# A change to a kernel

A Trainium2 kernel in raw Bass for eight cores. Each change is traced through the code before it is run; then its result is given, and at the end why.

## The inputs

From the reference program:

~~~python
kernel_name = 'mk_macaron_d1_jaxref_r2_fcdcc5'
_drawn_inputs = setup_inputs
def setup_inputs(seed: int=0):
    np.random.seed(seed)
    _w = jnp.asarray
    def _L0_attn_setup():
        import jax, jax.numpy as jnp
        import numpy as np
        import math
        B, T, D, H = (2, 1024, 512, 16)
        DH = D // H
        def _rope_tensor(t, dh):
            pos = jnp.arange(t, dtype=jnp.float32)
            angles = pos[:, None] / 10000.0 ** (jnp.arange(0, dh, 2, dtype=jnp.float32) / dh)
            rope = jnp.stack([jnp.cos(angles), jnp.sin(angles)], axis=-1).reshape(t, dh)
            return rope
        def _rotate(x):
            return jnp.stack([-x[..., 1::2], x[..., 0::2]], axis=-1).reshape(x.shape)
        key = jax.random.key(seed)
        k1, k2, k3 = jax.random.split(key, 3)
        x = jax.random.normal(k1, (B, T, D), dtype=jnp.float32)
        Wqkv = jax.random.normal(k2, (3 * D, D), dtype=jnp.float32) * 0.02
        bqkv = jnp.zeros((3 * D,), dtype=jnp.float32)
        Wproj = jax.random.normal(k3, (D, D), dtype=jnp.float32) * 0.02
        bproj = jnp.zeros((D,), dtype=jnp.float32)
        return {'x': x, 'Wqkv': Wqkv, 'bqkv': bqkv, 'Wproj': Wproj, 'bproj': bproj}
    _L0_attn_in = _L0_attn_setup()
    def _L0_ffn_setup():
        import jax, jax.numpy as jnp
        import numpy as np
        D_MODEL = 512
        M = 64
        INNER = 16
        key = jax.random.key(seed)
        ks = jax.random.split(key, 9)
        def init(k, shape, fan_in):
            bound = 1.0 / np.sqrt(fan_in)
            return jax.random.uniform(k, shape, jnp.float32, -bound, bound)
        x = jax.random.normal(ks[0], (16, 2048, D_MODEL), dtype=jnp.float32)
        Win = init(ks[1], (D_MODEL, M), D_MODEL)
        bin_ = init(ks[2], (M,), D_MODEL)
        W1 = init(ks[3], (M, INNER), 1)
        b1 = init(ks[4], (M, INNER), 1)
        W2 = init(ks[5], (M, INNER), INNER)
        b2 = init(ks[6], (M,), INNER)
        Wout = init(ks[7], (M, D_MODEL), M)
        bout = init(ks[8], (D_MODEL,), M)
        return {'x': x, 'Win': Win, 'bin_': bin_, 'W1': W1, 'b1': b1, 'W2': W2, 'b2': b2, 'Wout': Wout, 'bout': bout}
    _L0_ffn_in = _L0_ffn_setup()
    _d = {'L0_attn_x': _L0_attn_in['x'], 'L0_attn_Wqkv': _L0_attn_in['Wqkv'], 'L0_attn_bqkv': _L0_attn_in['bqkv'], 'L0_attn_Wproj': _L0_attn_in['Wproj'], 'L0_attn_bproj': _L0_attn_in['bproj'], 'L0_ffn_Win': _L0_ffn_in['Win'], 'L0_ffn_bin_': _L0_ffn_in['bin_'], 'L0_ffn_W1': _L0_ffn_in['W1'], 'L0_ffn_b1': _L0_ffn_in['b1'], 'L0_ffn_W2': _L0_ffn_in['W2'], 'L0_ffn_b2': _L0_ffn_in['b2'], 'L0_ffn_Wout': _L0_ffn_in['Wout'], 'L0_ffn_bout': _L0_ffn_in['bout']}
    _x0 = _d['L0_attn_x']
    _d['L0_attn_x'] = jax.random.normal(jax.random.fold_in(jax.random.key(seed), 1), (4, 2048, 512), dtype=_x0.dtype)
    del _x0
    return _d
def setup_inputs(seed=0):
    import zlib
    import numpy as np
    out = dict(_drawn_inputs(seed))
    spreads = {'L0_attn_bqkv': (0.0, 0.1), 'L0_attn_bproj': (0.0, 0.1)}
    factors = {'L0_ffn_bin_': 8.0}
    for name, (base, spread) in spreads.items():
        noise = np.random.default_rng([zlib.crc32(name.encode()), seed]).standard_normal(out[name].shape)
        drawn = base * np.exp(spread * noise) if base else spread * noise
        out[name] = jnp.asarray(drawn.astype(out[name].dtype))
    for name, factor in factors.items():
        out[name] = (out[name] * factor).astype(out[name].dtype)
    return out
~~~

## The kernel

This version passes the check below. Parts that the changes do not touch are left out, as marked.

~~~python
from contextlib import ExitStack
import numpy as np
import concourse.bass as bass
from concourse import mybir
F32 = mybir.dt.float32
F32R = mybir.dt.float32r
BF16 = mybir.dt.bfloat16
ALU = mybir.AluOpType
ACT = mybir.ActivationFunctionType
AX_X = mybir.AxisListType.X
P = 128
B, S, D, H = 4, 2048, 512, 16
DH = D // H
CORES = 8
PARTNERS = CORES // B
M, INNER = 64, 16
KC = D // P
GT = 4
GTOK = GT * P
# ... lines 20 to 24 left out
NE = M * INNER // P
# ... lines 26 to 34 left out
TURNED = [(j, half) for j in range(GT) for half in range(2) if half == 1 or j in OWN_TILES]
# ... lines 36 to 39 left out
T_USES = [("turn", n, kc) for n in range(2) for kc in range(KC)]
F_USES = [("s",)] + [("hidden", j) for j in range(NE)] + [("inner",)] + [("ffn", j) for j in range(GT)]
Q_USES = [("qkv", j, n) for j in range(GT) for n in range(2) if n > 0 or j in OWN_TILES] + [
    ("qkv", j, 2) for j in range(GT)]
WISH = (6, 6, 0, 6, 0)
class FirstClock:
# ... lines 46 to 49 left out
        self.banks = {k: [0.0, 0.0] for k in "tfqr"}
        self.uses = dict.fromkeys("tfqr", 0)
        self.done = {}
    def hold(self, engine, ready, time):
        self.now[engine] = max(self.now[engine], ready) + time
        return self.now[engine] + self.HOP
    def bank(self, kind):
        return {"turn": "t", "qkv": "q", "turn_qk": "r"}.get(kind, "f")
    def needs(self, g, x):
        kind, *n = x
        at = {"s": [(g, *T_USES[KC - 1])], "hidden": [(g, "s")], "inner": [(g, "hidden", NE - 1)],
              "ffn": [(g, "inner"), (g - 1, "stats", 1)],
              "qkv": [(g, *T_USES[-1])]}.get(kind, [])
        if kind == "stats":
            at = [(g, "ffn", GT - 1)] if n == [1] else [(g - 2, "norm", 1)]
        elif kind == "norm":
            at = [(g, "stats", *n), (g - 1, "turn", n[0], KC - 1)]
        elif kind == "turn":
            at = [(g, "norm", n[0]), (g - 1, *(Q_USES[-1] if n[0] == 1 else F_USES[0]))]
        elif kind == "qkv" and n[1] < 2:
            at = at + [(g - 1, "rope", n[0])]
        elif kind == "rope":
            at = [(g, "qkv", n[0], 1)]
        elif kind == "turn_qk":
            at = [(g, "rope", TURNED[n[0]][0])]
        ready = max([self.done.get(y, 1e9) for y in at if y[0] >= 0], default=0.0)
# ... lines 76 to 81 left out
    def take(self, g, x):
        kind, *n = x
        if kind in self.TENSOR:
            b = self.bank(kind)
            slot = self.uses[b] % 2
            done = self.hold("pe", self.start(g, x), self.TENSOR[kind])
            self.uses[b] += 1
            if kind in ("turn", "s", "turn_qk", "hidden", "inner"):
                done = self.hold("act", done, 0.5)
            if kind not in ("hidden", "inner"):
                done = self.hold("dve", done, 1.2 if kind == "ffn" else 0.6)
            self.banks[b][slot] = done
        elif kind == "stats":
            done = self.hold("dve", self.needs(g, x), 3.6 if n == [0] else 1.6)
        elif kind == "norm":
            done = self.hold("dve", self.hold("act", self.needs(g, x), 0.4), 2.2)
        else:
            own = n[0] in OWN_TILES
            done = self.hold("dve", self.hold("pool", self.needs(g, x), 4.9 if own else 2.5), 1.1 if own else 0.6)
        self.done[g, *x] = done
def first_steps():
    clock, out = FirstClock(), []
# ... lines 104 to 119 left out
def norms_and_projections(nc, sem, small, ps, w, x_in_all, x_mid, pairs, q_t, k_t, v_all):
    steps = first_steps()
# ... lines 122 to 128 left out
    with ExitStack() as ctx:
        def sb(n, shape, dt=F32):
            return ctx.enter_context(nc.sbuf_tensor("f_" + n, shape, dt))
# ... lines 132 to 151 left out
        bias_in, masks_in, win_high, win_low = sem("bias_in"), sem("masks_in"), sem("win_high"), sem("win_low")
# ... lines 153 to 165 left out
        q_done, q_free, v_out = sem("q_done"), sem("q_free"), sem("v_out")
# ... lines 167 to 175 left out
        def wait_f_bank(eng, g, n):
            m = n - F_BANKS
            owner = f_owner[m]
            nth = f_nth[m] - (f_per[owner] if m < 0 else 0)
            eng.wait_ge(f_free[owner], g * f_per[owner] + (SLOT_CREDIT + nth))
# ... lines 181 to 183 left out
        def slot_of(g):
            return g // 2, g % 2
        def sync_part(sp, load_first_operands, load_early_operands):
# ... lines 187 to 240 left out
            def store_x(g):
                _, slot = slot_of(g)
                wait_f_taken(sp, g, ("ffn", GT - 1))
                rows = bass.ds(g * GTOK // PARTNERS, GTOK // PARTNERS)
# ... lines 245 to 288 left out
        def tensor_part(pe, beside):
# ... lines 290 to 294 left out
            def turn(g, n, kc):
# ... lines 296 to 299 left out
                for j in range(GT):
                    mm = pe.transpose(ps_t[:, use % 2, P * j:P * j + P], xn[:, n, j, P * kc:P * kc + P], ident[:, :])
                mm.then_inc(t_done, 1)
            def inputs(g):
# ... lines 304 to 307 left out
                for kc in range(KC):
                    for w_part, x_part in SPLITS:
                        mm = pe.matmul(ps_f[:, use % 2, :], win[:, w_part, kc, :], xt[:, 0, x_part, kc, :],
                                       start=kc == 0 and (w_part, x_part) == SPLITS[0],
                                       stop=kc == KC - 1 and (w_part, x_part) == SPLITS[-1])
                mm.then_inc(f_done, 1)
# ... lines 314 to 321 left out
            def inner_out(g):
# ... lines 323 to 326 left out
                for j in range(NE):
                    lane = slice(DH * (j % 4), DH * (j % 4) + DH)
                    mm = pe.matmul(ps_f[lane, use % 2, :], w2[:, j, :], hid[:, j, :], start=j < 4, stop=j >= NE - 4)
                mm.then_inc(f_done, 1)
# ... lines 331 to 337 left out
            def project(g, j, n):
# ... lines 339 to 343 left out
                for kc in range(KC):
                    for x_part, w_part in SPLITS:
                        mm = pe.matmul(ps_q[:, use % 2, :], xt[:, 1, x_part, kc, P * j:P * j + P],
# ... lines 347 to 349 left out
                mm.then_inc(q_done, 1)
            def turn_heads(g, h):
# ... lines 352 to 355 left out
                for hg in range(NHG):
                    mm = pe.transpose(ps_r[:, h % 2, P * hg:P * hg + P],
                                      turned_in[:, tile % TURNED_SLOTS, D * half + P * hg:D * half + P * hg + P],
                                      ident[:, :])
                mm.then_inc(r_done, 1)
# ... lines 361 to 423 left out
        def vector_part(dve, beside):
# ... lines 425 to 514 left out
            for n, (g, (kind, *x)) in enumerate(steps):
# ... lines 516 to 526 left out
        def heads_stored(eng, groups):
            for slot in range(PARTS_SLOTS):
                eng.wait_ge(qk_out[slot], QK_OUT_CREDIT + groups * parts_uses * 32)
        def values_stored(eng, groups):
            eng.wait_ge(v_out, V_OUT_CREDIT + 16 * groups)
# ... lines 532 to 542 left out
        def stored(eng, groups=KG):
            heads_stored(eng, groups)
            eng.wait_ge(v_out, V_OUT_CREDIT + 16 * groups)
            for slot in range(2):
                eng.wait_ge(x_out[slot], 16 * (groups // 2))
        return {"steps": steps, "sync": sync_part, "gpsimd": gpsimd_part, "tensor": tensor_part, "scalar": scalar_part,
# ... lines 549 to 555 stand in the diff
SUM_LAG = 2
PAIR = 2
NARROW = ("pv", "sum", "den")
BESIDE_COST = 0.7
ROW_SLOTS = 8
ONES_ROWS = 2
MAX_ROWS = 3 * DH + ONES_ROWS
# ... lines 563 to 566 left out
FTOK = FT * P
# ... lines 568 to 587 left out
def chunk_width(g, r, c):
    return PARTNERS * P * ((GT * g + r) % PARTNERS + 1) if c == chunks_of(g, r) - 1 else GTOK
# ... lines 590 to 593 left out
    for hg, g in UNITS:
# ... lines 595 to 598 left out
    hg, g, h, r, c = x[1:]
    return r == GT - 1 and c == chunks_of(g, r) - 1
def main_steps():
    pairs = [(hg, g, t) for hg, g in UNITS for t in tiles_of(g) if t % PAIR == 0]
    out = []
    for n in range(len(pairs) + 1):
        if n < len(pairs):
            hg, g, first = pairs[n]
            for t in range(first, first + PAIR):
                out += [("st", hg, g, t, h) for h in range(HG)]
                out += [("cut", hg, g, t)] if triangular(g, t) else []
                out += [("add", hg, g, t) for some in sum_groups(g) if t in some[1:]]
        if n > 0:
# ... lines 612 to 620 left out
            if last:
                out.append(("take", hg, g))
# ... lines 623 to 625 left out
def tensor_time(step):
    whole = {"st": 0.23, "pv": 0.88, "den": 0.86, "sum": 0.86}.get(step[0], 0.0)
    return whole * (GTOK - first_query(*step[2:4])) / GTOK if whole else 0.0
def attention(nc, sem, steps, before, consts, ps, w, pairs, q_t, k_t, v_all, yt_all, memory):
    count, nth = {}, {}
    for x in steps:
        kind = adder(*x[1:3]) if x[0] == "add" else {"chunk": "top", "rows": "top"}.get(x[0])
        for k in (x[0], kind):
# ... lines 634 to 640 stand in the diff
    groups = [(x[1], x[2], x[3]) for x in steps if x[0] == "sum"]
    group_order = sorted(groups, key=lambda x: tile_at[x])
    slot_of_group = {x: n % SUM_SLOTS for n, x in enumerate(group_order)}
    assert groups == group_order
    unit_at = {u: n for n, u in enumerate(UNITS)}
    row_order = [x[1:] for x in steps if x[0] == "negate"]
    row_slot = {x: n % ROW_SLOTS for n, x in enumerate(row_order)}
    den_first, den_last, sums_before = {}, {}, {}
    n_sums = 0
    for x in steps:
# ... lines 651 to 654 left out
        elif x[0] == "take":
            sums_before[x] = n_sums
    q_sb, k_sb, v_sb, probs, sums, y_den = (memory[n] for n in ("q_sb", "k_sb", "v_sb", "probs", "sums", "y_den"))
# ... lines 658 to 663 left out
    scored, max_free, rows_taken = sem("scored"), sem("max_free"), sem("rows_taken")
    negated, high_done, high_back, rows_ready = sem("negated"), sem("high_done"), sem("high_back"), sem("rows_ready")
    st_done, exp_done, sums_used = sem("st_done"), sem("exp_done"), sem("sums_used")
# ... lines 667 to 674 left out
    def wait_probs(eng, hg, g, t):
        if triangular(g, t):
            eng.wait_ge(cut_done, nth["cut", hg, g, t])
        else:
            eng.wait_ge(exp_done, nth["st", hg, g, t, HG - 1])
    def cut(pool, zero, hg, g, t):
        c0 = first_query(g, t)
        pool.wait_ge(exp_done, nth["st", hg, g, t, HG - 1])
        block = probs[:, tile_at[hg, g, t] % PROB_SLOTS, :, c0:c0 + P]
        pool.affine_select(block, block, [[0, HG], [1, P]], ALU.is_ge, zero, base=0, channel_multiplier=-1)\
            .then_inc(cut_done, 1)
    def wait_adds(eng, hg, g, t):
        eng.wait_ge(adds_done[adder(hg, g)], nth[adder(hg, g), hg, g, t])
    def add_through(x):
        some = next(s for s in sum_groups(x[1]) if x[2] in s)
        return x[0], x[1], max(x[2], some[1])
    def main_done(eng, hg):
        last = (hg, QG - 1, tiles_of(QG - 1)[-1])
        eng.wait_ge(st_done, nth["st", *last, HG - 1])
        eng.wait_ge(tile_used, tile_at[last] + 1)
    def divided(g, first):
        return [x[2:] for x in steps if x[:2] == ("divide", NHG - 1)].index((g, first)) + 1
# ... lines 697 to 702 stand in the diff
    def load_qk(sp, hg, g, pieces=1, piece=0, landed=None):
        a = hg % 2
        for tile, source, parts, n_tok in ((k_sb[a], k_t, (0, 1, 0), S // QG), (q_sb[a], q_t, (0, 0, 1), GTOK)):
            width = n_tok // pieces
            at = g * n_tok + piece * width
            for n, part in enumerate(parts):
                src = source[hg, part, :, bass.ds(at, width)]
                sp.dma_start(tile[n:3 * DH:3, :, at:at + width].bitcast(F32),
# ... lines 711 to 749 left out
        for hg, g in UNITS:
# ... lines 751 to 769 left out
    def add(eng, hg, g, t):
        x = (hg, g, t)
        first = group_of[x]
        some = next(s for s in sum_groups(g) if t in s)
        c0 = first_query(g, t)
        out = sums[:, slot_of_group[first], :, c0:]
        if t == some[1]:
            n = groups.index(first)
# ... lines 778 to 780 left out
            source = probs[:, tile_at[hg, g, t - 1] % PROB_SLOTS, :, c0:]
# ... lines 782 to 785 left out
        eng.tensor_tensor(out, source, probs[:, tile_at[x] % PROB_SLOTS, :, c0:], ALU.add)\
           .then_inc(adds_done[adder(hg, g)], 1)
    def divide(eng, hg, g, first):
        n = unit_at[hg, g]
        end = next(e for f, e in pieces_of(hg) if f == first)
        eng.wait_ge(inverted, nth["invert", hg, g, end - 1])
        eng.wait_ge(y_taken, nth["take", hg, g])
# ... lines 793 to 802 stand in the diff
            if h == 0 and r == 0 and c == 0:
                pe.wait_ge(qk_early_in, 6 * 16)
        elif h == 0 and c == 0 and (r == 0 or early_rows(hg, g, r - 1)):
# ... lines 806 to 824 stand in the diff
        n, a = nth["st", hg, g, t, h] - 1, hg % 2
        if n == 0:
            before["banks_free"](pe)
        if t == 0 and h == 0 and (hg, g) in ROWS_SET:
            pe.wait_ge(ones_set, ROWS_SET[hg, g])
# ... lines 830 to 839 stand in the diff
    def products(pe, hg, g, t):
        x, a = (hg, g, t), hg % 2
        if t == 0:
            for half in range(g + 1):
                pe.wait_ge(v_in[a][half], (hg // 2 + 1) * 16)
            if unit_at[hg, g] > 0:
                of = UNITS[unit_at[hg, g] - 1]
                pe.wait_ge(y_taken, nth["take", *of])
        wait_probs(pe, hg, g, t)
        c0 = first_query(g, t)
        for h in range(HG):
            lane = slice(DH * h, DH * h + DH)
            mm = pe.matmul(ps[lane, Y_BANK, c0:GTOK], v_sb[a][:, t, lane], probs[:, tile_at[x] % PROB_SLOTS, h, c0:GTOK],
                           start=t == 0, stop=t == tiles_of(g)[-1])
        if x in group_of:
            mm.then_inc(tile_used, 1)
    def denominators(pe, kind, hg, g, t):
        x = (hg, g, t)
        c0 = first_query(g, t)
        if kind == "sum":
            some = next(s for s in sum_groups(g) if t in s)
            wait_adds(pe, hg, g, some[-1])
            source = sums[:, slot_of_group[x], :, :]
        else:
            source = probs[:, tile_at[x] % PROB_SLOTS, :, :]
        step = (kind, hg, g, t)
        if step == den_first[hg, g] and unit_at[hg, g] > 0:
            of = UNITS[unit_at[hg, g] - 1]
            pe.wait_ge(inverted, nth["invert", *of, GT - 1])
        for h in range(HG):
            mm = pe.matmul(ps[DH * h:DH * h + DH, DEN_BANK, c0:GTOK], ones[:, :], source[:, h, c0:GTOK],
                           start=step == den_first[hg, g], stop=step == den_last[hg, g])
        mm.then_inc(sums_used if kind == "sum" else tile_used, 1)
    def tensor_step(pe, kind, *x):
        if kind == "chunk":
            chunk(pe, *x)
        elif kind == "rows":
            rows(pe, *x)
        elif kind == "st":
# ... lines 879 to 881 left out
        elif kind in ("sum", "den"):
            denominators(pe, kind, *x)
    def scalar_step(act, kind, *x):
        if kind == "rows":
            hg, g, h = x
# ... lines 887 to 893 stand in the diff
            if h == 0 and tile >= PROB_SLOTS:
                earlier = tiles[tile - PROB_SLOTS]
                act.wait_ge(tile_used, tile - PROB_SLOTS + 1)
                if earlier in group_of:
                    wait_adds(act, *add_through(earlier))
            c0 = first_query(g, t)
            if n == 0:
# ... lines 901 to 907 stand in the diff
            n = unit_at[x]
            act.wait_ge(tile_used, tile_at[hg, g, tiles_of(g)[-1]] + 1)
            if n >= 2:
                act.wait_ge(y_out[n % 2], 16 * (n // 2))
            act.copy(y_den[:, n % 2, 0, :], ps[:, Y_BANK, :]).then_inc(y_taken, 1)
    def vector_step(dve, kind, *x):
        if kind == "chunk":
            hg, g, h, r, c = x
# ... lines 916 to 922 stand in the diff
                    before["masks_ready"](dve)
                mask = masks_bf[:, :, :].rearrange("p a k -> p (a k)")
                dve.tensor_tensor_reduce(scores, scores, mask[:, GTOK - width:GTOK], 1.0, MASK,
                                         ALU.add, ALU.max, largest).then_inc(max_free, 1)
            else:
                dve.tensor_reduce(largest, scores, AX_X, ALU.max).then_inc(max_free, 1)
        elif kind == "negate":
            hg, g, h = x
            slot = row_slot[x]
            dve.wait_ge(max_free, nth["chunk", hg, g, h, GT - 1, chunks_of(g, GT - 1) - 1])
# ... lines 933 to 936 left out
        elif kind == "high":
            slot = row_slot[x]
            dve.wait_ge(negated, nth["negate", *x] * (GT // PARTNERS))
            dve.tensor_reduce(neg_parts[:, slot, :, 0].bitcast(F32R), halves[:, slot, :, 0:1], AX_X, ALU.max)\
               .then_inc(high_done, 1)
        elif kind == "back":
            slot = row_slot[x]
            dve.wait_ge(high_done, nth["high", *x])
            dve.tensor_reduce(halves[:, slot, :, 1], neg_parts[:, slot, :, 0:1], AX_X, ALU.max, negate=True)\
               .then_inc(high_back, 1)
        elif kind == "low":
            slot = row_slot[x]
            dve.wait_ge(high_back, nth["back", *x])
            dve.tensor_reduce(neg_parts[:, slot, :, 1], halves[:, slot, :, :], AX_X, ALU.add)\
               .then_inc(rows_ready, 1)
        elif kind == "invert":
            hg, g, r = x
            n = unit_at[hg, g]
            if r == 0:
                dve.wait_ge(tile_used, tile_at[hg, g, tiles_of(g)[-1]] + 1)
                dve.wait_ge(sums_used, sums_before["take", hg, g])
# ... lines 958 to 960 left out
            dve.reciprocal(y_den[:, n % 2, 1, some], ps[:, DEN_BANK, some]).then_inc(inverted, 1)
    return {"sync": sync_part, "load_first_operands": load_first_operands,
            "load_early_operands": load_early_operands, "load_first_pairs": load_first_pairs, "gpsimd_start": gpsimd_start,
            "add": add, "cut": cut, "divide": divide, "tensor_step": tensor_step,
# ... lines 965 to 967 left out
            "exp_done": exp_done, "unit_at": unit_at,
            "exps": count["st"], "y_taken": y_taken, "takes": count["take"],
            "inverted": inverted, "inverses": count["invert"]}
FINAL_TENSOR_TIME = {"early": 1.95, "proj": 0.65, "turn": 0.22, "inputs": 1.3, "hidden": 0.11, "inner": 0.92, "out": 0.87}
EARLY_FROM = GT // FT
FINAL_STAT_TICKS = 2 * FT + 1
ROWS_OF, TURNED_OF = (0, 0, 0, 1), (0, 1, 0, 2)
# ... lines 975 to 988 left out
LOAD_AT, BESIDE_AT, BESIDE_PACE = (KG - 1, "qkv", 0, 1), (KG - 1, "qkv", 2, 1), 2.0
LEAD, PACE, SLACK, TOGETHER, FLUSH = 64, 1.0, 0.0, 0.3, 1.0
LOAD_EARLY_AT = (KG - 1, "turn_qk", 0)
class Clock:
    LOADED = 14.5
    RELOADED = 10.0
    HOP = {"pe": 0.28, "act": 0.16, "dve": 0.15, "pool": 0.15}
    FREED = 20.0
    LANDED = {(0, 1, 0): 8.0, (0, 1, 1): 28.0}
    SWITCH = 0.11
# ... lines 999 to 1010 stand in the diff
        start = max(self.now[engine], ready)
        self.now[engine] = start + time
        return start + time + self.HOP[engine]
    def matmul(self, kind, ready, time):
        switch = self.SWITCH if self.narrow != (kind in NARROW) else 0.0
        self.narrow = kind in NARROW
        return self.hold("pe", ready, time + switch)
# ... lines 1018 to 1023 stand in the diff
        kind = x[0]
# ... lines 1025 to 1031 stand in the diff
        if kind == "last_split":
            return self.done.get(("divide", NHG - 1, x[1] // EARLY_FROM, FT * (x[1] % EARLY_FROM)), 1e9)
        if kind == "norm":
            if x[1] >= EARLY_FROM and ("take", *UNITS[-1]) not in self.done:
                return 1e9
            n = had_before(ROWS_OF, x[1])
            return self.at("stats", x[1]) if n is None or ("turn", n, KC - 1) in self.done else 1e9
# ... lines 1039 to 1048 stand in the diff
            ready = max(self.at("st", hg, g, t, HG - 1), self.at("cut", hg, g, t))
            if t == 0:
                ready = max(ready, self.now["act"] if UNITS.index((hg, g)) else 0.0)
            return ready
        if kind == "sum":
            some = next(s for s in sum_groups(x[2]) if x[3] in s)
            return self.at("add", x[1], x[2], some[-1])
        if kind == "den":
# ... lines 1057 to 1062 stand in the diff
            elif kind == "proj":
                needs = [("last_split", f), ("early", f, x[2]) if f >= EARLY_FROM else ("bias", f)]
            elif kind == "turn":
                needs = [("norm", f)]
            elif kind == "inputs":
# ... lines 1068 to 1075 left out
            if n is not None and kind in ("turn", "inputs", "hidden", "inner"):
                needs.append({"turn": ("inputs", n), "inputs": ("hidden", n, NE - 1), "hidden": ("inner", n),
                              "inner": ("out", n, FT - 1)}[kind])
            ready = max([ready] + [self.done.get(y, 1e9) for y in needs])
            return ready
        return None
    def take(self, x):
        kind = x[0]
# ... lines 1084 to 1113 stand in the diff
            slot = self.slot_of[hg, g, t]
            self.slots[slot] = max(self.slots[slot], done)
        elif kind == "add":
            hg, g, t = x[1:]
            some = next(s for s in sum_groups(g) if t in s)
            if t == some[1]:
                self.group_slot = self.groups % SUM_SLOTS
                self.groups += 1
                self.done["slot", hg, g, some[0]] = self.group_slot
            ready = max(self.at("st", hg, g, t, HG - 1), self.at("cut", hg, g, t), self.sum_slots[self.done["slot", hg, g, some[0]]])
            columns = HG * (GTOK - first_query(g, t))
            if adder(hg, g) == "vector":
                done = self.hold("dve", ready, 0.1 + columns / 960.0)
            else:
                done = self.hold("pool", ready, 0.1 + columns / 456.0)
            for tile in (t, t - 1):
                self.slots[self.slot_of[hg, g, tile]] = max(self.slots[self.slot_of[hg, g, tile]], done)
        elif kind in ("pv", "sum", "den"):
# ... lines 1132 to 1135 left out
            else:
                slot = self.slot_of[x[1:]]
                self.slots[slot] = max(self.slots[slot], done)
        elif kind == "take":
            done = self.hold("act", self.now["pe"] + self.HOP["pe"], 0.48)
        elif kind == "invert":
            done = self.hold("dve", self.at("take", *x[1:3]) - 0.48, 0.9)
        elif kind == "divide":
            end = next(e for f, e in pieces_of(x[1]) if f == x[3])
            last = x[1] == NHG - 1
            done = self.hold("dve" if last else "pool", self.at("invert", *x[1:3], end - 1), 0.35 if last else 1.25)
        elif kind == "w_proj":
            done = self.hold("pool", self.hold("act", 0.0, 0.48), 1.25)
        elif kind == "split":
            done = self.hold("pool", self.hold("act", 0.0, 0.48), 1.25)
        elif kind == "last_split":
            f = x[1]
            ready = self.at("divide", NHG - 1, f // EARLY_FROM, FT * (f % EARLY_FROM))
            done = self.hold("dve", self.hold("act", ready, 0.27), 0.35)
        elif kind == "bias":
            done = self.hold("pool", 0.0, 2.5)
        elif kind == "stats":
            done = self.hold("dve", self.at("proj", x[1], FT - 1), 1.8)
        elif kind == "norm":
            done = self.hold("dve", self.hold("act", self.at("stats", x[1]), 0.3), 1.9)
# ... lines 1161 to 1166 stand in the diff
            if kind in ("turn", "inputs"):
                done = self.hold("dve", self.hold("act", pe, 0.27), 0.33)
            else:
# ... lines 1170 to 1177 stand in the diff
    at = main.index(("take", 0, 0)) + 1
    main[at:at] = [("w_proj", kc) for kc in range(KC)]
    finals = ["final%d" % f for f in range(FG)]
    streams = {"small": [], "rows": [], "top": chunk_steps(), "main": main, "early": []}
    for f in range(FG):
# ... lines 1183 to 1186 left out
    n_chunks = len(streams["top"])
    whole = sum(tensor_time(x) for x in main)
    out, done, chunks = [], 0.0, 0
    def emit(name):
        nonlocal done, chunks
        x = streams[name].pop(0)
        clock.take(x)
        out.append(x)
        done += tensor_time(x)
        if x[0] == "chunk":
# ... lines 1197 to 1199 left out
            if last_chunk(x):
                streams["small"] += [(kind, *x[1:4]) for kind in ("negate", "high", "back", "low")]
        elif x[0] == "low":
            streams["rows"].append(("rows", *x[1:]))
    def open_to(name):
# ... lines 1205 to 1207 left out
        if name in finals or name == "early":
            second = x[1] if x[0] == "split" else x[1] >= EARLY_FROM
            opened = ("divide", NHG - 1, 0, FT) if second else ("take", NHG - 2, QG - 1)
            if opened not in clock.done or (streams["top"] or streams["rows"]) and x[0] in FINAL_TENSOR_TIME:
                return None
        ready = clock.ready(x)
        return -1.0 if ready is None else ready if ready < 1e8 else None
    while any(streams.values()):
        ready = {n: r for n in streams if n != "small" and (r := open_to(n)) is not None}
# ... lines 1217 to 1222 left out
        now = clock.now["pe"]
# ... lines 1224 to 1228 left out
        emit(able[0] if able else min(ready, key=lambda n: ready[n]))
    return out
def beside_first(first, steps):
    at = next(n for n, (g, x) in enumerate(first) if (g, *x) == BESIDE_AT)
    early = steps[:next(n for n, x in enumerate(steps) if x[0] == "st")]
    beside, taken = {}, 0
    for n in range(at, len(first)):
        end = min(len(early), int((n - at + 1) * BESIDE_PACE))
        beside[n] = early[taken:end]
        taken = end
    return beside, steps[taken:]
def projection_and_last(nc, sem, att, steps, consts, ps, w, x_mid, yt_all, y_den, memory, out):
    others = ("bias", "split", "last_split", "w_proj", "stats", "norm")
    steps = [x for x in steps if x[0] in others or x[0] in FINAL_TENSOR_TIME]
    count, nth = {}, {}
    for x in steps:
        count[x[0]] = count.get(x[0], 0) + 1
        nth[x] = count[x[0]]
    by_act = ("hidden", "inner")
    uses = [x for x in steps if x[0] in FINAL_TENSOR_TIME]
    use_at = {x: n + 1 for n, x in enumerate(uses)}
    taken_at = {x: sum((y[0] in by_act) == (x[0] in by_act) for y in uses[:i + 1]) for i, x in enumerate(uses)}
    bank_of, before = {}, {}
    last_in, turn_of = {}, {}
    for x in uses:
        banks = final_banks(x)
        bank_of[x] = banks[turn_of.get(banks, 0) % len(banks)]
# ... lines 1256 to 1262 stand in the diff
    stats, mean_var, var_eps, std, rstd = (consts[n] for n in ("stats", "mean_var", "var_eps", "std", "rstd"))
    w_proj, w_stage, bias = (memory[n] for n in ("w_proj", "w_stage", "bias"))
    y_high, y_low, x_sb, xn, xt, hid, s_parts, inner = (memory[n] for n in (
        "y_high", "y_low", "x", "xn", "xt", "hid", "s_parts", "inner"))
    w_in, w_high, w_low = sem("l_w_in"), sem("l_w_high"), sem("l_w_low")
# ... lines 1268 to 1276 left out
        eng.wait_ge(taken[x[0] in by_act], taken_at[x])
# ... lines 1278 to 1291 left out
    def load_x(sp, n):
        sp.dma_start(x_sb[n][:, :, :], x_mid[bass.ds(n * GTOK, GTOK), :].rearrange("(j p) d -> p j d", p=P))\
# ... lines 1294 to 1308 left out
    def gpsimd_step(pool, kind, *x):
# ... lines 1310 to 1314 left out
        elif kind == "split":
            n, hg = x
            pool.wait_ge(split_high, nth["split", n, hg])
# ... lines 1318 to 1328 left out
    def tensor_step(pe, kind, *x):
# ... lines 1330 to 1335 left out
        if step == behind_main:
            pe.wait_ge(att["exp_done"], att["exps"])
# ... lines 1338 to 1342 left out
        bank = ps[:, bank_of[step], :]
        if kind in ("early", "proj"):
# ... lines 1345 to 1347 left out
            for hg in some:
                if j == 0 and hg == NHG - 1:
                    pe.wait_ge(last_split_low, nth["last_split", f])
                elif j == 0:
                    pe.wait_ge(split_low, nth["split", n, hg])
                for y_part, w_part in SPLITS:
                    mm = pe.matmul(bank[:, :], (y_high, y_low)[y_part][n][:, hg, P * tile:P * tile + P],
                                   w_proj[:, w_part, hg, :], start=hg == some[0] and (y_part, w_part) == SPLITS[0],
                                   stop=hg == some[-1] and (y_part, w_part) == SPLITS[-1])
        elif kind == "turn":
# ... lines 1358 to 1360 left out
            for j in range(FT):
                mm = pe.transpose(bank[:, P * j:P * j + P], xn[ROWS_OF[f]][:, j, P * kc:P * kc + P], ident[:, :])
        elif kind == "inputs":
            taken_from(pe, ("turn", f, KC - 1))
            for kc in range(KC):
                for w_part, x_part in SPLITS:
                    mm = pe.matmul(bank[:, 0:FTOK], win[:, w_part, kc, :], xt[TURNED_OF[f]][:, x_part, kc, :],
                                   start=kc == 0 and (w_part, x_part) == SPLITS[0],
                                   stop=kc == KC - 1 and (w_part, x_part) == SPLITS[-1])
        elif kind == "hidden":
# ... lines 1371 to 1373 left out
            mm = pe.matmul(bank[:, 0:FTOK], sel[:, j, :], s_parts[TURNED_OF[f]][:, :], start=True, stop=True)
        elif kind == "inner":
            taken_from(pe, ("hidden", f, NE - 1))
            for j in range(NE):
                lane = slice(DH * (j % 4), DH * (j % 4) + DH)
                mm = pe.matmul(ps[lane, bank_of[step], 0:FTOK], w2[:, j, :], hid[ROWS_OF[f]][:, j, :], start=j < 4,
                               stop=j >= NE - 4)
        elif kind == "out":
# ... lines 1382 to 1384 left out
            mm = pe.matmul(bank[:, :], inner[TURNED_OF[f]][:, P * j:P * j + P], w_out[:, :], start=True, stop=True)
        mm.then_inc(used, 1)
    def scalar_step(act, kind, *x):
# ... lines 1388 to 1408 left out
        elif kind == "turn":
# ... lines 1410 to 1416 left out
            act.copy(xt[TURNED_OF[f]][:, 0, kc, :], ps[:, bank_of[step], 0:FTOK]).then_inc(turned_high, 1)
# ... lines 1418 to 1438 left out
    def vector_step(dve, kind, *x):
# ... lines 1440 to 1444 left out
        if kind in ("early", "proj"):
# ... lines 1446 to 1450 left out
            else:
                dve.wait_ge(x_biased, FT * (nth["bias", f] - 1) + j + 1)
            dve.tensor_tensor(x_sb[n][:, tile, :], ps[:, bank_of[step], :], x_sb[n][:, tile, :], ALU.add)\
               .then_inc(taken[False], 1)
        elif kind == "last_split":
            some = columns(f)
            dve.wait_ge(last_split_high, nth["last_split", f])
# ... lines 1458 to 1487 left out
        elif kind == "turn":
            kc = x[1]
            dve.wait_ge(turned_high, nth[step])
# ... lines 1491 to 1493 left out
        elif kind == "inputs":
            dve.wait_ge(s_high, nth[step])
# ... lines 1496 to 1505 left out
def macaron_block(nc, x, w, out):
# ... lines 1507 to 1512 left out
    with ExitStack() as ctx:
        def sem(name):
            return ctx.enter_context(nc.semaphore(name))
        def tensors(stack, **shapes):
            return {n: stack.enter_context(nc.sbuf_tensor("s_" + n, shape, dt)) for n, (shape, dt) in shapes.items()}
# ... lines 1518 to 1524 left out
        ps = ctx.enter_context(nc.psum_tensor("ps", [P, 8, GTOK], F32))
        first = norms_and_projections(nc, sem, consts, ps, w, x, x_mid, pairs, q_t, k_t, v_all)
# ... lines 1527 to 1550 left out
        steps = all_steps()
        att = attention(nc, sem, steps, first, consts, ps, w, pairs, q_t, k_t, v_all, yt_all, memory)
        last = projection_and_last(nc, sem, att, steps, consts, ps, w, x_mid, yt_all, memory["y_den"], late, out)
# ... lines 1554 to 1631 left out
    both = np.stack([own, other], 1)
# ... lines 1633 to 1666 left out
    for core in range(CORES):
# ... lines 1668 to 1677 left out
~~~

## The check

Each version is built for the chip and then run in the instruction-level simulator with its race detector on. The run must end, and the outputs must be finite and agree with the reference within bounds. A version can fail by a data race, a semaphore race, a deadlock, NaN or inf, wrong values, a read of memory that it has not written, or a refusal by the build. The simulator fills memory that was never written with NaN and refuses most reads of bytes that still belong to an earlier tile.

## Change 1, to the kernel above

~~~diff
--- before.py
+++ after.py
@@ -549,7 +549,8 @@
                 "vector": vector_part, "projected": projected, "normalised": normalised, "rotated": rotated,
                 "values_stored": values_stored, "heads_stored": heads_stored, "masks_ready": masks_ready,
                 "banks_free": banks_free, "stored": stored, "pairs_stored": pairs_stored}
-M_BANKS, ST_BANKS = (0, 1, 2), (3, 4, 5)
+SCORE_BANKS, FIRST_BANKS, LAST_BANKS = (0, 1, 2, 3, 4, 5), (0, 1, 2), (3, 4, 5)
+TOPS, STS = 4, 4
 Y_BANK, DEN_BANK = 6, 7
 PROB_SLOTS, SUM_SLOTS = 4, 2
 QUAD = 2
@@ -634,7 +635,7 @@
             if k:
                 count[k] = count.get(k, 0) + 1
                 nth[k, *x[1:]] = count[k]
-    top_kind = [x for x in steps if x[0] in ("chunk", "rows")]
+    bank_of, user_before = score_banks(steps)
     tiles = [(x[1], x[2], x[3]) for x in steps if x[0] == "pv"]
     tile_at = {x: n for n, x in enumerate(tiles)}
     group_of = {(hg, g, t): (hg, g, some[0]) for hg, g in UNITS for some in sum_groups(g) for t in some}
@@ -697,6 +698,7 @@
     def max_banks_free(eng):
         eng.wait_ge(max_free, count["chunk"])
         eng.wait_ge(rows_taken, count["rows"])
+        eng.wait_ge(exp_done, max(nth[x] for x in steps if x[0] == "st" and bank_of[x] not in LAST_BANKS))
     def y_stored(eng, hg, g):
         n = unit_at[hg, g]
         eng.wait_ge(y_out[n % 2], 16 * (n // 2 + 1))
@@ -793,10 +795,10 @@
         y = y_den[:, n % 2, 0, P * first:P * end]
         eng.tensor_tensor(y, y, y_den[:, n % 2, 1, P * first:P * end], ALU.mult)\
            .then_inc(last_y_done if hg == NHG - 1 else y_done, 1)
-    def wait_max_bank(pe, n):
-        if n >= len(M_BANKS):
-            user = top_kind[n - len(M_BANKS)]
-            pe.wait_ge(max_free if user[0] == "chunk" else rows_taken, nth[user])
+    def wait_bank(pe, *x):
+        user = user_before[x]
+        if user:
+            pe.wait_ge({"chunk": max_free, "rows": rows_taken, "st": exp_done}[user[0]], nth[user])
     def chunk(pe, hg, g, h, r, c):
         n, a = nth["top", hg, g, h, r, c] - 1, hg % 2
         if early_rows(hg, g, r):
@@ -806,19 +808,18 @@
             operand_wait(pe, hg, g)
         if n == 0:
             before["normalised"](pe)
-        wait_max_bank(pe, n)
+        wait_bank(pe, "chunk", hg, g, h, r, c)
         width = chunk_width(g, r, c)
-        bank = ps[:, M_BANKS[n % len(M_BANKS)], :]
+        bank = ps[:, bank_of["chunk", hg, g, h, r, c], :]
         row = GTOK * g + P * r
         mm = pe.matmul(bank[:, 0:width], q_sb[a][0:3 * DH, h, row:row + P],
                        k_sb[a][0:3 * DH, h, GTOK * c:GTOK * c + width], start=True, stop=True)
         mm.then_inc(scored, 1)
     def rows(pe, hg, g, h):
-        n = nth["top", hg, g, h] - 1
-        wait_max_bank(pe, n)
+        wait_bank(pe, "rows", hg, g, h)
         pe.wait_ge(rows_ready, nth["low", hg, g, h])
         for r in range(GT):
-            mm = pe.transpose(ps[0:ONES_ROWS, M_BANKS[n % len(M_BANKS)], P * r:P * r + P],
+            mm = pe.transpose(ps[0:ONES_ROWS, bank_of["rows", hg, g, h], P * r:P * r + P],
                               neg_parts[:, row_slot[hg, g, h], r, :], ident[:, :])
         mm.then_inc(scored, 1)
     def scores_t(pe, hg, g, t, h):
@@ -830,10 +831,9 @@
             pe.wait_ge(pairs_in[hg % 2], 2 * 16)
         if t == 0:
             pe.wait_ge(rows_taken, nth["rows", hg, g, h])
-        if n >= len(ST_BANKS):
-            pe.wait_ge(exp_done, n - len(ST_BANKS) + 1)
+        wait_bank(pe, "st", hg, g, t, h)
         c0 = first_query(g, t)
-        out = ps[:, ST_BANKS[n % len(ST_BANKS)], :]
+        out = ps[:, bank_of["st", hg, g, t, h], :]
         mm = pe.matmul(out[:, c0:GTOK], k_sb[a][:, h, P * t:P * t + P], q_sb[a][:, h, GTOK * g + c0:GTOK * g + GTOK],
                        start=True, stop=True)
         mm.then_inc(st_done, 1)
@@ -887,7 +887,7 @@
             n = nth["top", hg, g, h] - 1
             act.wait_ge(scored, n + 1)
             act.copy(q_sb[hg % 2][3 * DH:MAX_ROWS, h, GTOK * g:GTOK * g + GTOK],
-                     ps[0:ONES_ROWS, M_BANKS[n % len(M_BANKS)], :]).then_inc(rows_taken, 1)
+                     ps[0:ONES_ROWS, bank_of["rows", hg, g, h], :]).then_inc(rows_taken, 1)
         elif kind == "st":
             hg, g, t, h = x
             n, tile = nth["st", hg, g, t, h] - 1, tile_at[hg, g, t]
@@ -901,7 +901,7 @@
                 before["projected"](act)
                 before["rotated"](act)
             act.wait_ge(st_done, n + 1)
-            act.activation(probs[:, tile % PROB_SLOTS, h, c0:GTOK], ps[:, ST_BANKS[n % len(ST_BANKS)], c0:GTOK], ACT.Exp)\
+            act.activation(probs[:, tile % PROB_SLOTS, h, c0:GTOK], ps[:, bank_of["st", hg, g, t, h], c0:GTOK], ACT.Exp)\
                .then_inc(exp_done, 1)
         elif kind == "take":
             hg, g = x
@@ -916,7 +916,7 @@
             n = nth["top", *x] - 1
             dve.wait_ge(scored, n + 1)
             width = chunk_width(g, r, c)
-            scores = ps[:, M_BANKS[n % len(M_BANKS)], 0:width]
+            scores = ps[:, bank_of["chunk", hg, g, h, r, c], 0:width]
             largest = chunk_max[:, row_slot[hg, g, h], r, c:c + 1]
             if c == chunks_of(g, r) - 1:
                 if n == 0:
@@ -999,12 +999,13 @@
     def __init__(self):
         self.now = dict.fromkeys(("pe", "act", "dve", "pool"), 0.0)
         self.done = {}
-        self.max_banks = [0.0] * len(M_BANKS)
-        self.st_banks = [0.0] * len(ST_BANKS)
+        self.banks, self.users = [0.0] * len(SCORE_BANKS), [None] * len(SCORE_BANKS)
+        self.bank_of, self.user_before, self.last_stage = {}, {}, False
         self.slots = [0.0] * PROB_SLOTS
         self.sum_slots = [0.0] * SUM_SLOTS
         self.final_banks, self.final_uses = {}, {}
-        self.tops = self.sts = self.tiles = self.groups = 0
+        self.tops, self.sts = [0.0] * TOPS, [0.0] * STS
+        self.tiles = self.groups = 0
         self.slot_of = {}
         self.narrow = False
     def hold(self, engine, ready, time):
@@ -1018,6 +1019,14 @@
     def final_bank(self, x):
         banks = final_banks(x)
         return banks[self.final_uses.get(banks, 0) % len(banks)]
+    def free_bank(self, x):
+        beside_stage_one = x[0] != "st" and len(self.sts) == STS
+        banks = LAST_BANKS if self.last_stage else FIRST_BANKS if beside_stage_one else SCORE_BANKS
+        return min(banks, key=lambda b: self.banks[b])
+    def use_bank(self, x):
+        b = self.free_bank(x)
+        self.bank_of[x], self.user_before[x], self.users[b] = b, self.users[b], x
+        return b
     def at(self, *step):
         return self.done.get(step, 0.0)
     def ready(self, x):
@@ -1025,7 +1034,7 @@
         if kind == "split":
             return self.done.get(("take", NHG - 2, QG - 1), 1e9) + self.RELOADED
         if kind == "chunk":
-            ready = max(self.max_banks[self.tops % len(M_BANKS)], self.LANDED.get((*x[1:3], x[4] * 2 // GT), 0.0))
+            ready = max(self.banks[self.free_bank(x)], self.tops[-TOPS], self.LANDED.get((*x[1:3], x[4] * 2 // GT), 0.0))
             if x[1] >= 2:
                 ready = max(ready, self.done.get(("take", x[1] - 2, QG - 1), 1e9) + self.LOADED)
             return ready
@@ -1039,10 +1048,10 @@
         if kind == "stats":
             return self.at("proj", x[1], FT - 1)
         if kind == "rows":
-            return max(self.max_banks[self.tops % len(M_BANKS)], self.at("low", *x[1:]))
+            return max(self.banks[self.free_bank(x)], self.tops[-TOPS], self.at("low", *x[1:]))
         if kind == "st":
             hg, g, t, h = x[1:]
-            ready = self.st_banks[self.sts % len(ST_BANKS)]
+            ready = max(self.banks[self.free_bank(x)], self.sts[-STS])
             return max(ready, self.done.get(("rows", hg, g, h), 1e9), self.FREED) if t == 0 else ready
         if kind == "pv":
             hg, g, t = x[1:]
@@ -1057,6 +1066,8 @@
             return self.at("cut", *x[1:])
         if kind in FINAL_TENSOR_TIME:
             ready = self.final_banks.get(self.final_bank(x), 0.0)
+            if not self.last_stage:
+                ready = max(b for n, b in enumerate(self.banks) if n not in LAST_BANKS)
             f = x[1]
             if kind == "early":
                 needs = [("split", f // EARLY_FROM, NHG - 2), ("bias", f)]
@@ -1084,30 +1095,28 @@
         done = None
         if kind == "chunk":
             width = chunk_width(*x[2:3], *x[4:6])
-            n, ready = self.tops % len(M_BANKS), self.ready(x)
-            self.tops += 1
+            ready = self.ready(x)
+            n = self.use_bank(x)
             pe = self.matmul(kind, ready, 0.015 + width / 2370.0 + (BESIDE_COST if self.now["pe"] < self.FREED else 0.0))
-            done = self.max_banks[n] = self.hold("dve", pe, 0.07 + width / 967.0)
+            done = self.banks[n] = self.hold("dve", pe, 0.07 + width / 967.0)
         elif kind in ("negate", "high", "back", "low"):
             of = {"high": "negate", "back": "high", "low": "back"}.get(kind)
             done = self.hold("dve", self.at(of, *x[1:]), 0.2 if kind == "negate" else 0.1)
         elif kind == "rows":
-            n = self.tops % len(M_BANKS)
             ready = self.ready(x)
-            self.tops += 1
+            n = self.use_bank(x)
             pe = self.matmul(kind, ready, 0.45)
-            done = self.max_banks[n] = self.hold("act", pe, 0.5)
+            done = self.banks[n] = self.hold("act", pe, 0.5)
         elif kind == "st":
             hg, g, t, h = x[1:]
             width = GTOK - first_query(g, t)
-            n = self.sts % len(ST_BANKS)
             ready = self.ready(x)
-            self.sts += 1
+            n = self.use_bank(x)
             pe = self.matmul(kind, ready, 0.015 + width / 2370.0)
             if h == 0:
                 self.slot_of[x[1:4]] = self.tiles % PROB_SLOTS
                 self.tiles += 1
-            done = self.st_banks[n] = self.hold("act", max(pe, self.slots[self.slot_of[x[1:4]]]), 0.05 + width / 1200.0)
+            done = self.banks[n] = self.hold("act", max(pe, self.slots[self.slot_of[x[1:4]]]), 0.05 + width / 1200.0)
         elif kind == "cut":
             hg, g, t = x[1:]
             done = self.hold("pool", self.at("st", hg, g, t, HG - 1), 0.65)
@@ -1161,6 +1170,7 @@
         elif kind in FINAL_TENSOR_TIME:
             bank = self.final_bank(x)
             ready = self.ready(x)
+            self.last_stage = True
             banks = final_banks(x)
             self.final_uses[banks] = self.final_uses.get(banks, 0) + 1
             pe = self.matmul(kind, ready, FINAL_TENSOR_TIME[kind])
@@ -1170,8 +1180,15 @@
                 done = self.hold("act" if kind in ("hidden", "inner") else "dve", pe, 0.35 if kind == "hidden" else 0.6)
             self.final_banks[bank] = done
         self.done[x] = done
-    def ready_for_bank(self, x):
-        return self.max_banks[(self.tops - 1) % len(M_BANKS)]
+        if kind in ("chunk", "rows"):
+            self.tops.append(done)
+        elif kind == "st":
+            self.sts.append(done)
+def score_banks(steps):
+    clock = Clock()
+    for x in steps:
+        clock.take(x)
+    return clock.bank_of, clock.user_before
 def all_steps():
     clock = Clock()
     main = main_steps()
@@ -1256,7 +1273,7 @@
         turn_of[banks] = turn_of.get(banks, 0) + 1
         before[x] = last_in.get(bank_of[x])
         last_in[bank_of[x]] = x
-    behind_main = next(x for x in uses if bank_of[x] > M_BANKS[-1])
+    behind_main = next(x for x in uses if bank_of[x] >= LAST_BANKS[0])
     behind_inverses = next(x for x in uses if bank_of[x] == DEN_BANK)
     ident, sel, win, b_in, w1, b1, w2, b2, w_out = (consts[n] for n in (
         "ident", "sel", "win", "b_in", "w1", "b1", "w2", "b2", "w_out"))
~~~

### Trace

1. Hunks in order.
   - Constants: `M_BANKS`, `ST_BANKS` give way to `SCORE_BANKS` (0 to 5), `FIRST_BANKS` (0 to 2), `LAST_BANKS` (3 to 5), `TOPS`, `STS`.
   - `attention`: `top_kind` goes; `bank_of, user_before = score_banks(steps)`.
   - `max_banks_free`: one more wait, on `exp_done`.
   - `wait_max_bank` becomes `wait_bank`, choosing among `max_free`, `rows_taken`, `exp_done`.
   - `chunk`, `rows`, `scores_t`: waits and PSUM banks come from the tables.
   - `scalar_step` (rows, st) and `vector_step` (chunk): read banks come from the tables.
   - `Clock`: `banks`, `users`, `last_stage`, lists `tops` and `sts`, `free_bank`, `use_bank`, new `ready` bounds; `ready_for_bank` goes.
   - `score_banks` replays a clock; `behind_main` compares with `LAST_BANKS[0]`.

2. Do the table keys exist? `bank_of[x]` is filled with whole steps: `("chunk", hg, g, h, r, c)`, `("rows", hg, g, h)`, `("st", hg, g, t, h)`. Lookups use `bank_of["chunk", hg, g, h, r, c]`, `bank_of["rows", hg, g, h]`, `bank_of["st", hg, g, t, h]`: the same tuples. `nth[user]` needs `nth[x[0], *x[1:]]`, which `nth[k, *x[1:]] = count[k]` with `k = x[0]` writes. The lookup closes. The `n` dropped in `rows` has no later use there; `n` in `scores_t` is still set and used for `n == 0`.

3. Can writer and reader disagree about a bank? PE, ACT and DVE all read one dictionary, computed once in `attention`. The replay takes the full `steps` in their final order. Even if the replay's times differed from those in `all_steps`, `bank_of` and `user_before` come from the same pass and match each other. No disagreement is possible.

4. Is every reuse of a bank ordered? `use_bank` sets `self.user_before[x], self.users[b] = self.users[b], x`, so each user names the immediate predecessor in its bank. First trips: nothing `st` has been taken, `len(self.sts) == STS` (4), so chunks and rows choose from 0, 1, 2. Chunk 0 takes bank 0 with user None; chunk 1 sees bank 0 busy and takes 1; chunk 2 takes 2; chunk 3 takes the earliest freed, say 0, and waits `max_free >= 1`, which is chunk 0's number.
   A middle trip: an `st` takes bank 1 last used by a rows step numbered 5; it waits `rows_taken >= 5`. A later chunk in bank 1 waits `exp_done` at that `st`'s number. Each semaphore is raised by a single engine in step order: `max_free` by DVE, the other two by ACT. The increments sit on the instruction that reads the bank, and the skill's PSUM page says engine-attached updates fire on completion. PE writes are thus behind the last reader.

5. Does a reader start after its matmul and collide with no other engine? The DVE chunk waits `scored`, the ACT exp waits `st_done`; both are raised on the matmul itself, and the matmul waited for the previous reader. ACT reading an old `st` in bank 4 and DVE touching a new chunk in bank 4 are therefore ordered through PE. The collision rule per bank and quadrant is met, including DVE's in-place write by `tensor_tensor_reduce`, whose completion is `max_free`.

6. Mixed contents in a bank: could a reader see old columns? Chunk writes and reads `0:width`; `st` writes and reads `c0:GTOK`; rows writes four 128-column transposes on `0:ONES_ROWS` and ACT reads exactly those 512 columns. The score matmuls carry `start=True`, so none accumulates on another kind's leftovers. Nothing stale is read.

7. Stage one's banks: may a chunk enter banks 3 to 5 too early? Before the first `st` it cannot (`FIRST_BANKS`). `beside_first` takes only `steps[:` first `st` `]`, the same boundary as `len(self.sts) == STS`. The first `st` has `if n == 0: before["banks_free"](pe)`, and a later chunk is issued on PE after that wait. The body of `banks_free` is left out; the version before the change sent all of banks 3, 4, 5 behind that wait, and the same banks are now behind it. If the first `st` takes one of 0 to 2, PE passed `before["normalised"]` at chunk 0.

8. Deadlock: the new waits make a chunk depend on an exp. Can that exp need something later on PE? The exp of tile n waits `tile_used >= n - 3`, and the adds of tile n - 4. `main_steps` emits `st` of pair m, then products and denominators of pair m - 1. Pair m uses the slots of pair m - 2, whose products were emitted in round m - 1, before the `st` of pair m. Adds stand in their own pair's round. So the exp depends only on steps earlier than its own `st`, hence earlier than the chunk. An `st` waiting on a chunk's `max_free` needs DVE to reach that chunk, also earlier. Every new edge points backward in `steps`, provided the engines walk that order; the driver loops are left out, but the old waits rested on it too.

9. Last stage. The first step in `FINAL_TENSOR_TIME` sets `self.last_stage = True`; afterwards `st` draws only from 3, 4, 5. `open_to` refuses such a step while `streams["top"]` or `streams["rows"]` is non-empty. So all users of banks 0 to 2 precede it. `max_banks_free` waits for all chunks, all rows and the largest `nth` of an `st` with `bank_of[x] not in LAST_BANKS`: all earlier in the order, so reachable and sufficient. The call site is left out. For banks 3 to 5, `behind_main` changes `> 2` into `>= 3`, the same integers, and waits `exp_done` for every `st`; chunks in those banks are covered by the earlier full count of `max_free`.

10. Does the loss of `exp_done >= n - 2` in `scores_t` free something else? It protected the three `st` banks, now covered individually. Probs slots are guarded on ACT by `tile_used`, and q and k reloads by `st_done`. Nothing printed leaned on it.

11. Schedule side effects. `neg_parts` and `chunk_max` have 8 slots by `row_slot`; a changed interleave could bring a later "high" nearer to old rows. Lines 933 to 936, in "negate", are left out, as are the selection lines 1217 to 1222 and 1224 to 1228. A chunk's DVE step waits the cumulative `scored`, which covers every earlier top step on PE. Only rows lagging by eight would matter, and the printed lines do not show that.

12. Names: `M_BANKS`, `ST_BANKS`, `top_kind`, `max_banks`, `ready_for_bank` have no use left in the printed lines after the diff. `self.tops[-TOPS]` and `self.sts[-STS]` start with four zeros, so indexing is legal. `free_bank` changes no state, so calling it from `ready` and then `use_bank` agrees. `score_banks` and `Clock` are module names, resolved at call time.

13. Weighing: no fault found. The riskiest new access is a chunk matmul into a bank that an `st` exp is still reading; `pe.wait_ge({"chunk": max_free, "rows": rows_taken, "st": exp_done}[user[0]], nth[user])` closes it. The remaining risk is in the schedule-dependent slots of step 11. The forecast is that the version passes.

Verdict before the run: it passes the check (chance of passing: 85 in 100).

### Result

The version passed the check. It also gave the right result on a Trainium2 chip.

## Why change 1 passed

A near version failed with a data race:

~~~text
PsumBankConflict: PSUM bank conflict (core 0): PE WRITE(ps) and the earlier DVE READ(ps) both use PSUM bank 4, partitions 0-31, and nothing orders them: the earlier instruction is DVE instruction #269 and engine PE is only synchronized with DVE instructions through #268.
Prior Instruction I-6506 : DVE TensorTensor wait:S[bias_in]>=16 out=[dt.float32@f_qkv_set+3584:[[6144, 128], [1, 512]]] in=[dt.float32@ps_set+2048:[[4096, 128], [1, 512]], dt.float32@f_bias_set+512:[[1536, 128], [1, 512]]] op=AluOpType.add  update:S[q_free]++1
[cut]
~~~

From that version to this one (the hunks that bear on the fault; 3 others are left out):

~~~diff
--- before.py
+++ after.py
@@ -550,5 +550,6 @@
                 "values_stored": values_stored, "heads_stored": heads_stored, "masks_ready": masks_ready,
                 "banks_free": banks_free, "stored": stored, "pairs_stored": pairs_stored}
-SCORE_BANKS, LAST_BANKS = (0, 1, 2, 3, 4, 5), (3, 4, 5)
+SCORE_BANKS, FIRST_BANKS, LAST_BANKS = (0, 1, 2, 3, 4, 5), (0, 1, 2), (3, 4, 5)
+TOPS, STS = 4, 4
 Y_BANK, DEN_BANK = 6, 7
 PROB_SLOTS, SUM_SLOTS = 4, 2
@@ -1004,4 +1005,5 @@
         self.sum_slots = [0.0] * SUM_SLOTS
         self.final_banks, self.final_uses = {}, {}
+        self.tops, self.sts = [0.0] * TOPS, [0.0] * STS
         self.tiles = self.groups = 0
         self.slot_of = {}
@@ -1018,8 +1020,10 @@
         banks = final_banks(x)
         return banks[self.final_uses.get(banks, 0) % len(banks)]
-    def free_bank(self):
-        return min(LAST_BANKS if self.last_stage else SCORE_BANKS, key=lambda b: self.banks[b])
+    def free_bank(self, x):
+        beside_stage_one = x[0] != "st" and len(self.sts) == STS
+        banks = LAST_BANKS if self.last_stage else FIRST_BANKS if beside_stage_one else SCORE_BANKS
+        return min(banks, key=lambda b: self.banks[b])
     def use_bank(self, x):
-        b = self.free_bank()
+        b = self.free_bank(x)
         self.bank_of[x], self.user_before[x], self.users[b] = b, self.users[b], x
         return b
~~~

The weakest place is a chunk or rows matmul issued beside stage one. `beside_first` interleaves steps from before the first `st` with the last steps of stage one, from `BESIDE_AT` on. Only that `st` runs `before["banks_free"](pe)`, so until then no printed wait orders such a matmul behind stage one's last reads of banks 4 and 5. `user_before` knows only users that its own clock placed.

The line that keeps this right is `banks = LAST_BANKS if self.last_stage else FIRST_BANKS if beside_stage_one else SCORE_BANKS`. `self.sts` starts with four zeros and grows only when an `st` is taken, so chunks and rows stay in banks 0 to 2 until then. Later ones follow `banks_free` on PE.

The near version chose from all six banks at once. Its message shows the result: a DVE add reading `ps_set+2048`, 2048 / 512 = bank 4, writing `f_qkv_set` and raising `q_free`, is stage one's projection add. PE writes bank 4 synchronised only through DVE instruction #268, while the reader is #269. The writer is cut from the message; the printed hunks keep only chunks and rows out of banks 3 to 5 before the first `st`, so it is one of those two kinds.

The rule comes from the message, and the Trainium skill's PSUM page agrees: two engines on one bank and quadrant must be ordered. The chip run was right.

The trace in hindsight. Step 7 decided it: it found that chunks and rows keep to `FIRST_BANKS` before the first `st`, that `beside_first` cuts at the same boundary, and that `banks_free` stands there. Step 4 closes reuse among the score steps, but alone it would not have caught the near version's fault, since stage one is absent from `user_before`. Step 13 named the chunk against an `st` exp as the riskiest access; the near run points at stage one's DVE read instead. Step 7 rested on the unseen body of `banks_free`, step 8 on the driver loops, step 9 on an unseen call site and on "small" being drained, step 11 on left-out "negate" lines. The pass settles these doubts for the simulator's runs, and the chip's result was right.

To carry over. When a bank allocator is widened to banks that an earlier stage also uses, check for each step issued beside that stage which wait covers the earlier stage's last reader, because the allocator's own predecessor table does not contain it.
